# A change to a kernel

A Trainium2 kernel in raw Bass. Each change is traced through the code before it is run; then its result is given, and at the end why.

## The inputs

From the reference program:

~~~python
kernel_name = 'mk_xattn_ffn_d1_seqx_r8_74f95d'
~~~

The reference program's inputs, by name, type and shape:

~~~text
x: float32 [4, 256, 256]
itok_BxS_13_99985: int32 [4, 256]
ctx_2048: float32 [4, 256, 256]
L0_ffn_router_w: float32 [16, 256]
L0_ffn_e_bias: float32 [16]
L0_ffn_gate_up_proj: float32 [16, 192, 256]
L0_ffn_down_proj: float32 [16, 256, 96]
L0_ffn_shared_gate_w: float32 [96, 256]
L0_ffn_shared_up_w: float32 [96, 256]
L0_ffn_shared_down_w: float32 [256, 96]
~~~

## The kernel

This version passes the check below. Parts that the changes do not touch are left out, as marked.

~~~python
from contextlib import ExitStack
import concourse.bass as bass
from concourse import mybir
F32 = mybir.dt.float32
F32R = mybir.dt.float32r
I32 = mybir.dt.int32
U8 = mybir.dt.uint8
BF16 = mybir.dt.bfloat16
ALU = mybir.AluOpType
ACT = mybir.ActivationFunctionType
AX = mybir.AxisListType
P = 128
TOKENS = 1024
D = 256
KC = D // P
HALF = 512
HALVES = TOKENS // HALF
TT = HALF // P
E1 = 4
VOCAB = 12500
PER_EXPERT = VOCAB // E1
EPS = 1e-5
E2 = 16
TOP = 4
I = 96
CH = E2 * I // P
ITEMS = CH + 1
RW = I
SHK = P + I
SH = KC * SHK
CW = 2 * KC * P
GU = SH + CH * CW
WARM_UP = 20
LAG = 2
SENTINEL = -3.0e38
MARK = 3.0e38
STAGE = 1024
SLOTS = 4
GROUP = 32
BY_MATMUL = 2
GROUPS = BY_MATMUL * P // GROUP
SPREADS = 4
RING = HALVES * KC
NORMS = 2 * HALVES
BY_VECTOR = ((0, 2), (0, 2), (0, 1), (0, 2))
def weight_pieces():
    pieces = [("ctx", e * KC * D, KC * D) for e in range(E1)]
    pieces += [("gu", 0, SH), ("gu", SH, STAGE), ("wd0", 0, D)]
    for c in range(0, CH, STAGE // D):
        pieces += [("wd", c * D, STAGE)]
        pieces += [("gu", SH + at * CW, STAGE) for at in range(c + 2, min(c + 6, CH), STAGE // CW)]
    return pieces
def build(nc, x_d, xt_d, ids_d, ctx_d, bias_d, gu_d, wd0_d, wd_d, consts_d, out_d):
# ... lines 54 to 56 left out
    with ExitStack() as ctx:
        def sb(name, shape, dt=F32):
            return ctx.enter_context(nc.sbuf_tensor(name, shape, dt))
        def sem(name):
            return ctx.enter_context(nc.semaphore(name))
        x = sb("x", [P, HALVES * TT, D])
        xt = sb("xt", [P, KC, TOKENS])
        stage = sb("stage", [P, SLOTS, STAGE])
        ctx_hi = sb("ctx_hi", [P, E1, KC, D], F32R)
        ctx_lo = sb("ctx_lo", [P, E1, KC, D], F32R)
        gu_hi = sb("gu_hi", [P, GU], F32R)
        gu_lo = sb("gu_lo", [P, GU], F32R)
        wd_hi = sb("wd_hi", [P, ITEMS, D], F32R)
        wd_lo = sb("wd_lo", [P, ITEMS, D], F32R)
        consts_sb = sb("consts_sb", [P, P + E2 + GROUPS])
        pick_rows = sb("pick_rows", [P, GROUPS, GROUP], F32R)
        warm = sb("warm", [P, HALF], BF16)
        ids = sb("ids", [P, TOKENS], I32)
        beyond = sb("beyond", [P, E1 - 1, TOKENS], U8)
        stats = sb("stats", [P, TT, 6])
        meanvar = sb("meanvar", [P, NORMS, TT, 2])
        vareps = sb("vareps", [P, NORMS, TT])
        rstd = sb("rstd", [P, NORMS, TT])
        shift = sb("shift", [P, NORMS, TT])
        power = sb("power", [P, TT])
        xn = sb("xn", [P, TT, D])
        xn_hi = sb("xn_hi", [P, HALVES, KC, HALF], F32R)
        xn_lo = sb("xn_lo", [P, HALVES, KC, HALF], F32R)
        act_sb = sb("act_sb", [P, 2, HALF])
        prod = sb("prod", [P, 2, HALF])
        hid = sb("hid", [P, 2, HALF])
        h_hi = sb("h_hi", [P, RING + 1, HALF], F32R)
        h_lo = sb("h_lo", [P, RING + 1, HALF], F32R)
        logits = sb("logits", [P, HALF])
        bias = sb("bias", [P, E2])
        scores = sb("scores", [P, TT, E2])
        biased = sb("biased", [P, TT, E2 + 4])
        best = sb("best", [P, TT, 8])
        marked = sb("marked", [P, TT, E2 + 4])
        weight = sb("weight", [P, TT, E2])
        wsum = sb("wsum", [P, TT])
        wsume = sb("wsume", [P, TT])
        winv = sb("winv", [P, TT])
        comb_parts = sb("comb_parts", [P, TT, 3 * E2], F32R)
        combt = sb("combt", [P, HALF], F32R)
        comb_row = sb("comb_row", [P, HALVES, HALF])
        comb_d = nc.dram_tensor("comb_d", (HALVES, E2, HALF), F32, kind="Internal").ap()
        bank = [ctx.enter_context(nc.psum_tensor(f"bank{n}", [P, HALF], F32)) for n in range(8)]
# ... lines 105 to 114 left out
        rows_out, rows_copied = [sem(f"rows_out{h}") for h in range(HALVES)], sem("rows_copied")
        combt_zero, pick_rows_set, x1_copied = sem("combt_zero"), sem("pick_rows_set"), sem("x1_copied")
        dstep = sem("dstep")
        varied, powered, shifted = sem("varied"), sem("powered"), sem("shifted")
        normed_v, normed_a = sem("normed_v"), sem("normed_a")
        x1_turned = sem("x1_turned")
        side_done = sem("side_done")
        xhi_done, xlo_done = sem("xhi_done"), sem("xlo_done")
        z_done, z_first, z_silu, h1_done = sem("z_done"), sem("z_first"), sem("z_silu"), sem("h1_done")
        h1_high = sem("h1_high")
        z_picked = sem("z_picked")
        x1_done = sem("x1_done")
        rw_done, logits_done, scored, combined, combt_done = sem("rw_done"), sem("logits_done"), sem("scored"), sem("combined"), sem("combt_done")
        gate_done, up_done, silu_done, prod_done = sem("gate_done"), sem("up_done"), sem("silu_done"), sem("prod_done")
        hid_done, hhi_done, hlo_done, down_done = sem("hid_done"), sem("hhi_done"), sem("hlo_done"), sem("down_done")
        acc_done, out_ready = sem("acc_done"), sem("out_ready")
        early = 8
        items = [(0, c) for c in range(early + 1)] + [(1, 0)]
        items += [(0, c) for c in range(early + 1, ITEMS)] + [(1, c) for c in range(1, ITEMS)]
        N = len(items)
        place = {item: g for g, item in enumerate(items)}
        side_order = [("n1", 0, 0, 4), ("n1", 0, 1, 5), ("n1", 1, 0, 4), ("n1", 1, 1, 5),
                      ("n2", 0, 0, 4), ("n2", 0, 1, 5), ("router", 0, 0, 5)]
        for g in range(1, N):
            if g == 1:
                side_order += [("combt", 0, 0, 4)]
            if g <= BY_MATMUL:
                side_order += [("spread", *items[g], 4 + g % 2)]
            if g == BY_MATMUL:
                side_order += [("x1", 1, 0, 5), ("x1", 1, 1, 4)]
            if g == place[1, 0] - 2:
                side_order += [("n2", 1, 0, 4), ("n2", 1, 1, 5)]
            if g == place[1, 0] + 1:
                side_order += [("router", 1, 0, 5)]
            if g == place[1, 1] - 1:
                side_order += [("combt", 1, 0, 5)]
        side_at = {u[:3]: n for n, u in enumerate(side_order)}
        def wait_side_read(eng, b, n):
            before = [u for u in side_order[:n] if u[3] == b]
            if not before:
                return
            what, h, k, _ = before[-1]
            if what in ("n1", "n2"):
                count = (HALVES * KC if what == "n2" else 0) + h * KC + k + 1
                eng.wait_ge(xhi_done, count)
                eng.wait_ge(xlo_done, count)
            elif what == "x1":
                eng.wait_ge(x1_copied, k + 1)
            elif what == "spread":
                eng.wait_ge(prod_done, routed(place[h, k]))
            elif what == "router":
                eng.wait_ge(scored, h + 1)
            else:
                eng.wait_ge(rows_copied, h + 1)
        ring_order = [("z", n, e) for n in range(6) for e in range(E1)]
        ring_order += [("z", 6, 0), ("z", 6, 1), ("x1", 0, 0), ("x1", 0, 1), ("z", 6, 2), ("z", 6, 3)]
        ring_order += [("z", 7, 0), ("z", 7, 1), ("gate", 0, 0), ("up", 0, 0), ("z", 7, 2), ("z", 7, 3)]
        ring_at = {u: n for n, u in enumerate(ring_order)}
        def ring_bank(what, n, e):
            return first_ring[ring_at[what, n, e] % len(first_ring)]
        def wait_ring_read(eng, what, n, e):
            at = ring_at[what, n, e] - len(first_ring)
            if at < 0:
                return
            what, n, e = ring_order[at]
            if what == "z" and e == 0:
                eng.wait_ge(z_first, n + 1)
            elif what == "z":
                eng.wait_ge(z_picked, n * (E1 - 1) + e)
            elif what == "x1":
                eng.wait_ge(normed_v, (HALVES + 1) * TT // 2)
                eng.wait_ge(normed_a, (HALVES + 1) * TT // 2)
        def side_bank(what, h, c):
            return bank[side_order[side_at[what, h, c]][3]]
        def widths(c):
            return I if c == 0 else P
        def gu_cols(c, k, up):
            if c == 0:
                at = k * SHK + up * P
                return slice(at, at + I)
            at = SH + (c - 1) * CW + (k * 2 + up) * P
            return slice(at, at + P)
        def outs(h):
            last = h == HALVES - 1
            parts = [2 if last and k == KC - 1 else 1 for k in range(KC)]
            return [(k, slice(n * HALF // parts[k], (n + 1) * HALF // parts[k])) for k in range(KC) for n in range(parts[k])]
        def parts_of_chunk(c):
            at = (c - 1) * P
            return [(max(e * I, at) - at, min((e + 1) * I, at + P) - at, e)
                    for e in range(at // I, (at + P - 1) // I + 1)]
        def by_dma(g):
            return routed(g) - 1 - BY_MATMUL
        def spread(n):
            if n % SPREADS < 2:
                return x[:, 0:TT].rearrange("p t d -> p (t d)")[:, n % SPREADS * HALF:(n % SPREADS + 1) * HALF]
            return ids[:, (n % SPREADS - 2) * HALF:(n % SPREADS - 1) * HALF].bitcast(F32)
        def gu_piece(c):
            return piece_at["gu", 0 if c == 0 else SH + (c - 1) * CW // STAGE * STAGE]
        def wd_piece(c):
            return piece_at["wd0", 0] if c == 0 else piece_at["wd", (c - 1) * D // STAGE * STAGE]
        mixes = [(layer, h, m) for layer in (1, 2) for h in range(HALVES) for m in range(KC)]
        mixed = {mix: n for n, mix in enumerate(mixes)}
        def wait_mixed(eng, n):
            layer, h, m = mixes[n]
            eng.wait_ge(h1_done if layer == 1 else x1_done, h * KC + m + 1)
# ... lines 220 to 226 left out
        def routed(g):
            return sum(c > 0 for _, c in items[:g + 1])
        def wait_down(eng, g):
            h, c = items[g]
            if c == ITEMS - 1:
                eng.wait_ge(acc_done, (h + 1) * KC)
            else:
                eng.wait_ge(down_done, downs.index(g) + 1 - h)
        def gate_bank(g):
            return work[2 * ((g + 1) % 2)]
        def up_bank(g):
            return work[2 * ((g + 1) % 2) + 1]
# ... lines 239 to 253 left out
        def tile_to_norm(n, t):
            if n != HALVES:
                return x[:, n % HALVES * TT + t]
            at = t % (TT // KC) * D
            return ring_bank("x1", 0, t // (TT // KC))[:, at:at + D]
        def wait_normed(eng, n, t):
            mine = t in BY_VECTOR[n]
            before = sum((u in BY_VECTOR[n]) == mine for u in range(t))
            eng.wait_ge(normed_v if mine else normed_a, n * TT // 2 + before + 1)
        block = ctx.enter_context(nc.Block())
        @block.sync
        def _(sp):
            def load_piece(n):
                if n >= SLOTS:
                    sp.wait_ge(w_hi, n - SLOTS + 1)
                    sp.wait_ge(w_lo, n - SLOTS + 1)
                dram, st, _, _ = piece_aps(n)
                sp.dma_start(st, dram).then_inc(slot_in[n % SLOTS], 16)
            sp.dma_start(x[:, 0:TT // 2], x_d[:, 0:TT // 2]).then_inc(x_in[0], 16)
            sp.dma_start(x[:, TT // 2:TT], x_d[:, TT // 2:TT]).then_inc(x_in[1], 16)
            load_piece(0)
            sp.dma_start(consts_sb[:], consts_d).then_inc(consts_in, 16)
            for n in range(1, SLOTS):
                load_piece(n)
            sp.dma_start(x[:, TT:], x_d[:, TT:]).then_inc(x_in[2], 16)
            sp.dma_start(ids[:], ids_d.partition_broadcast(P)).then_inc(ids_in, 16)
            sp.dma_start(xt[:], xt_d).then_inc(xt_in, 16)
            sp.dma_start(bias[:], bias_d.partition_broadcast(P)).then_inc(bias_in, 16)
            for n in range(SLOTS, len(pieces) - 2):
                load_piece(n)
            def write_output(h):
                for n, (k, t) in enumerate(outs(h)):
                    sp.wait_ge(out_ready, h * KC + n + 1)
                    s = slice(h * HALF + t.start, h * HALF + t.stop)
                    sp.dma_start(out_d[:, k, s], xt[:, k, s]).then_inc(out_written, 16)
            def write_rows(h):
                sp.wait_ge(rows_copied, h + 1)
                sp.dma_start(comb_d[h], comb_row[2 * E2:3 * E2, h]).then_inc(rows_out[h], 16)
                sp.wait_ge(rows_out[h], 16)
            def spread_rows(g):
                h, c = items[g]
                n = by_dma(g)
                if n >= SPREADS:
                    sp.wait_ge(prod_done, n + BY_MATMUL - SPREADS + 1)
                for first, last, e in parts_of_chunk(c):
                    sp.dma_start(spread(n)[first:last],
                                 comb_d[h, e].partition_broadcast(last - first)).then_inc(spread_in[n % SPREADS], 16)
            write_rows(0)
            for g in range(BY_MATMUL + 1, N):
                if g == place[1, 1]:
                    write_rows(1)
                if items[g][1] > 0:
                    spread_rows(g)
                if g in (4, 6):
                    load_piece(len(pieces) - 2 + (g == 6))
                if g == place[1, SPREADS]:
                    write_output(0)
            write_output(1)
            sp.wait_ge(out_written, 16 * sum(len(outs(h)) for h in range(HALVES)))
        @block.gpsimd
        def _(pool):
            nc.gpsimd.memset(warm[:], 0.0).then_inc(warm_set, 1)
            nc.gpsimd.memset(power[:], -0.5).then_inc(consts, 1)
            nc.gpsimd.memset(biased[:, :, E2:], SENTINEL).then_inc(consts, 1)
            pool.wait_ge(consts, 2)
            def low_part(n):
                pool.wait_ge(w_hi, n + 1)
                pool.wait_ge(slot_in[n % SLOTS], 16 * (n // SLOTS + 1))
                _, st, hi, lo = piece_aps(n)
                if pieces[n][2] < STAGE:
                    nc.gpsimd.tensor_tensor(lo, st, hi.bitcast(F32), ALU.subtract).then_inc(w_lo, 1)
                    return
                for part in range(2):
                    s = slice(part * STAGE // 2, (part + 1) * STAGE // 2)
                    ins = nc.gpsimd.tensor_tensor(lo[:, s], st[:, s], hi[:, s].bitcast(F32), ALU.subtract)
                ins.then_inc(w_lo, 1)
            def rstd_of(n, count, cols=slice(0, TT)):
                pool.wait_ge(varied, count)
                nc.gpsimd.tensor_tensor(rstd[:, n, cols], vareps[:, n, cols], power[:, cols], ALU.pow).then_inc(powered, 1)
            nc.gpsimd.memset(combt[:].bitcast(F32), 0.0).then_inc(combt_zero, 1)
            rstd_of(0, 1, slice(0, TT // 2))
            rstd_of(0, 2, slice(TT // 2, TT))
            for n in range(E1):
                low_part(n)
            rstd_of(1, 3)
            pool.wait_ge(consts_in, 16)
            nc.gpsimd.tensor_copy(pick_rows[:], consts_sb[:, P + E2:].unsqueeze(2).to_broadcast([P, GROUPS, GROUP])).then_inc(pick_rows_set, 1)
            for n in range(E1, early_pieces):
                low_part(n)
            rstd_of(2, 4)
            low_part(early_pieces)
            low_part(early_pieces + 1)
            rstd_of(3, 5)
            for n in range(early_pieces + 2, len(pieces)):
                low_part(n)
        @block.scalar
        def _(act):
            def high_part(n):
                act.wait_ge(slot_in[n % SLOTS], 16 * (n // SLOTS + 1))
                _, st, hi, _ = piece_aps(n)
                nc.scalar.activation(hi, st, ACT.Copy).then_inc(w_hi, 1)
            def x_high(what, h, k):
                act.wait_ge(side_done, side_at[what, h, k] + 1)
                if what == "n2":
                    act.wait_ge(z_done, (mixed[1, h, KC - 1] + 1) * E1)
                nc.scalar.activation(xn_hi[:, h, k], side_bank(what, h, k)[:], ACT.Copy).then_inc(xhi_done, 1)
            def first_z(n):
                act.wait_ge(z_done, n * E1 + 1)
                if n >= 2:
                    wait_mixed(act, n - 2)
                nc.scalar.activation(prod[:, n % 2], ring_bank("z", n, 0)[:], ACT.Copy).then_inc(z_first, 1)
            def apply_norm(n, tiles=range(TT)):
                act.wait_ge(shifted, n + 2 if n > 0 or tiles[0] > 0 else 1)
                if n > 0:
                    what, hh = [("n1", 0), ("n1", 1), ("n2", 0)][n - 1]
                    act.wait_ge(side_done, side_at[what, hh, 1] + 1)
                for t in tiles:
                    if t not in BY_VECTOR[n]:
                        nc.scalar.activation(xn[:, t], tile_to_norm(n, t), ACT.Identity, bias=shift[:, n, t:t + 1],
                                             scale=rstd[:, n, t:t + 1]).then_inc(normed_a, 1)
            def silu_z(n):
                act.wait_ge(z_picked, (n + 1) * (E1 - 1))
                if n >= 2:
                    wait_mixed(act, n - 2)
                nc.scalar.activation(act_sb[:, n % 2], prod[:, n % 2], ACT.Silu).then_inc(z_silu, 1)
            def score(h):
                nc.scalar.preload_act_table(ACT.Sigmoid)
                act.wait_ge(side_done, side_at["router", h, 0] + 1)
                if h:
                    act.wait_ge(combined, h)
                nc.scalar.activation(scores[:].rearrange("p t e -> p (t e)"),
                                     side_bank("router", h, 0)[:, 0:TT * E2], ACT.Sigmoid).then_inc(scored, 1)
                nc.scalar.preload_act_table(ACT.Silu)
            def combine_rows(h):
                act.wait_ge(combt_zero, 1)
                act.wait_ge(side_done, side_at["combt", h, 0] + 1)
                if h == 0:
                    nc.scalar.activation(combt[0:2 * E2], side_bank("combt", h, 0)[0:2 * E2, :], ACT.Copy).then_inc(combt_done, 1)
                nc.scalar.activation(comb_row[2 * E2:3 * E2, h], side_bank("combt", h, 0)[2 * E2:3 * E2, :], ACT.Copy).then_inc(rows_copied, 1)
            def copy_x1(h):
                act.wait_ge(normed_v, HALVES * TT // 2)
                for pair in range(KC):
                    act.wait_ge(side_done, side_at["x1", h, pair] + 1)
                    at = h * TT + pair * (TT // KC)
                    nc.scalar.activation(x[:, at:at + TT // KC].rearrange("p t d -> p (t d)"),
                                         side_bank("x1", h, pair)[:], ACT.Copy).then_inc(x1_copied, 1)
            def router_logits(h):
                act.wait_ge(gate_done, place[h, 0] + 1)
                if h:
                    act.wait_ge(side_done, side_at["router", h - 1, 0] + 1)
                nc.scalar.activation(logits[RW:, :], gate_bank(place[h, 0])[RW:, :], ACT.Copy).then_inc(logits_done, 1)
            def silu_gate(g):
                w = widths(items[g][1])
                act.wait_ge(gate_done, g + 1)
                if g >= 2:
                    act.wait_ge(hid_done, g - 1)
                else:
                    act.wait_ge(h1_done, HALVES * KC)
                nc.scalar.activation(act_sb[0:w, g % 2], gate_bank(g)[0:w, :], ACT.Silu).then_inc(silu_done, 1)
            def hid_high(g):
                w = widths(items[g][1])
                act.wait_ge(hid_done, g + 1)
                if g in former:
                    wait_down(act, former[g])
                elif g < RING:
                    act.wait_ge(z_done, (mixed[2, g // KC, KC - 1] + 1) * E1)
                nc.scalar.activation(h_hi[0:w, slot[g]], hid[0:w, g % 2], ACT.Copy).then_inc(hhi_done, 1)
            nc.scalar.preload_act_table(ACT.Silu)
            apply_norm(0, range(TT // 2))
# ... lines 423 to 452 left out
            router_logits(0)
            silu_gate(0)
            score(0)
            hid_high(0)
            late_pieces = {1: 9, 2: 10, 3: 11, 5: 12, 6: 13, 7: 14}
            for g in range(1, N):
                if g == place[1, 0] - 1:
                    x_high("n2", 1, 0)
                    x_high("n2", 1, 1)
                if g == place[1, 0] + 2:
                    score(1)
                if g == place[1, 0]:
                    router_logits(1)
                if g == BY_MATMUL + 1:
                    copy_x1(1)
                silu_gate(g)
                if g == 1:
                    combine_rows(0)
                if g in late_pieces:
                    high_part(late_pieces[g])
                if g == place[1, 1] - 1:
                    combine_rows(1)
                hid_high(g)
                if g == 5:
                    apply_norm(3)
        @block.vector
        def _(dve):
            steps = [0]
            def step(ins):
                steps[0] += 1
                ins.then_inc(dstep, 1)
                return steps[0]
            def tile_stats(n, t):
                if n > HALVES:
                    dve.wait_ge(x1_copied, t // (TT // KC) + 1)
                elif n == HALVES:
                    dve.wait_ge(x1_turned, t // (TT // KC) + 1)
                step(nc.vector.bn_stats(stats[:, t], tile_to_norm(n, t)))
            def layer_norm_vars(n, tiles=range(TT)):
                dve.wait_ge(dstep, steps[0])
                for t in tiles:
                    step(nc.vector.bn_aggr(meanvar[:, n, t], stats[:, t]))
                dve.wait_ge(dstep, steps[0])
                s = slice(tiles[0], tiles[-1] + 1)
                nc.vector.tensor_scalar(vareps[:, n, s], meanvar[:, n, s, 1], EPS, None, ALU.add).then_inc(varied, 1)
            def layer_norm_apply(n, tiles=range(TT)):
                dve.wait_ge(powered, n + 2 if n > 0 or tiles[0] > 0 else 1)
                s = slice(tiles[0], tiles[-1] + 1)
                nc.vector.scalar_tensor_tensor(out=shift[:, n, s], in0=meanvar[:, n, s, 0], scalar=-1.0, in1=rstd[:, n, s],
                                               op0=ALU.mult, op1=ALU.mult).then_inc(shifted, 1)
                if n > 0:
                    what, hh = [("n1", 0), ("n1", 1), ("n2", 0)][n - 1]
                    dve.wait_ge(side_done, side_at[what, hh, 1] + 1)
                for t in tiles:
                    if t in BY_VECTOR[n]:
                        nc.vector.tensor_scalar(xn[:, t], tile_to_norm(n, t), meanvar[:, n, t, 0:1], rstd[:, n, t:t + 1],
                                                ALU.subtract, ALU.mult).then_inc(normed_v, 1)
            def x_low(what, h, k):
                n = (HALVES * KC if what == "n2" else 0) + h * KC + k
                dve.wait_ge(xhi_done, n + 1)
                dve.wait_ge(side_done, side_at[what, h, k] + 1)
                nc.vector.tensor_tensor(xn_lo[:, h, k], side_bank(what, h, k)[:], xn_hi[:, h, k].bitcast(F32),
                                        ALU.subtract).then_inc(xlo_done, 1)
            def thresholds(h, experts=range(1, E1)):
                dve.wait_ge(ids_in, 16)
                for e in experts:
                    last = step(nc.vector.tensor_scalar(beyond[:, e - 1, h * HALF:(h + 1) * HALF],
                                                        ids[:, h * HALF:(h + 1) * HALF],
                                                        float(e * PER_EXPERT), None, ALU.is_ge))
                return last
            def pick(n, masked, experts=range(1, E1)):
                h = mixes[n][1]
                dve.wait_ge(z_first, n + 1)
                dve.wait_ge(dstep, masked)
                for e in experts:
                    dve.wait_ge(z_done, n * E1 + e + 1)
                    if e > 1:
                        dve.wait_ge(z_picked, n * (E1 - 1) + e - 1)
                    nc.vector.copy_predicated(prod[:, n % 2], beyond[:, e - 1, h * HALF:(h + 1) * HALF],
                                              ring_bank("z", n, e)[:]).then_inc(z_picked, 1)
            def hidden_1(n):
                _, h, m = mixes[n]
                b = h * KC + m
                dve.wait_ge(z_silu, b + 1)
                last = step(nc.vector.tensor_tensor(hid[:, b % 2], act_sb[:, n % 2], prod[:, n % 2], ALU.mult))
                dve.wait_ge(dstep, last)
                nc.vector.tensor_scalar(h_hi[:, b], hid[:, b % 2], 1.0, None, ALU.mult).then_inc(h1_high, 1)
                dve.wait_ge(h1_high, b + 1)
                nc.vector.tensor_tensor(h_lo[:, b], hid[:, b % 2], h_hi[:, b].bitcast(F32),
                                        ALU.subtract).then_inc(h1_done, 1)
            def add_block_1(n):
                _, h, m = mixes[n]
                dve.wait_ge(xt_in, 16)
                dve.wait_ge(z_picked, (n + 1) * (E1 - 1))
                o = xt[:, m, h * HALF:(h + 1) * HALF]
                nc.vector.tensor_tensor(o, prod[:, n % 2], o, ALU.add).then_inc(x1_done, 1)
            def router_low_rows():
                n = gu_piece(0)
                dve.wait_ge(w_hi, n + 1)
                dve.wait_ge(w_lo, n + 1)
                hi, lo = (w[:, 0:SH].rearrange("p (k c) -> p k c", k=KC) for w in (gu_hi, gu_lo))
                nc.vector.tensor_copy(hi[:, :, RW + E2:RW + 2 * E2], lo[:, :, RW:RW + E2].bitcast(F32)).then_inc(rw_done, 1)
            def mark_best(h):
                dve.wait_ge(scored, h + 1)
                dve.wait_ge(consts, 2)
                dve.wait_ge(bias_in, 16)
                last = step(nc.vector.tensor_tensor(
                    biased[:, :, 0:E2], scores[:], bias[:].unsqueeze(1).to_broadcast([P, TT, E2]), ALU.add))
                dve.wait_ge(dstep, last)
                for t in range(TT):
                    last = step(nc.vector.max(best[:, t], biased[:, t, 0:E2]))
                dve.wait_ge(dstep, last)
                last = step(nc.vector.memset(best[:, :, TOP:], SENTINEL))
                dve.wait_ge(dstep, last)
                for t in range(TT):
                    last = step(nc.vector.match_replace(marked[:, t], best[:, t], biased[:, t], MARK))
                return last
            def normalise_scores(h, marks):
                if h:
                    dve.wait_ge(side_done, side_at["combt", h - 1, 0] + 1)
                dve.wait_ge(dstep, marks)
                last = step(nc.vector.scalar_tensor_tensor(out=weight[:], in0=marked[:, :, 0:E2], scalar=MARK, in1=scores[:],
                                                           op0=ALU.is_equal, op1=ALU.mult))
                dve.wait_ge(dstep, last)
                last = step(nc.vector.tensor_reduce(wsum[:], weight[:], AX.X, ALU.add))
                dve.wait_ge(dstep, last)
                last = step(nc.vector.tensor_scalar(wsume[:], wsum[:], 1e-20, None, ALU.add))
                dve.wait_ge(dstep, last)
                last = step(nc.vector.reciprocal(winv[:], wsume[:]))
                dve.wait_ge(dstep, last)
                high, low = comb_parts[:, :, 0:E2], comb_parts[:, :, E2:2 * E2]
                comb = comb_parts[:, :, 2 * E2:].bitcast(F32)
                last = step(nc.vector.tensor_tensor(comb, weight[:], winv[:].unsqueeze(2).to_broadcast([P, TT, E2]), ALU.mult))
                dve.wait_ge(dstep, last)
                last = step(nc.vector.tensor_copy(high, comb))
                dve.wait_ge(dstep, last)
                nc.vector.tensor_tensor(low, comb, high.bitcast(F32), ALU.subtract).then_inc(combined, 1)
            def product(g):
                if items[g][1] == 0:
                    return
                dve.wait_ge(silu_done, g + 1)
                n = by_dma(g)
                if n < 0:
                    dve.wait_ge(side_done, side_at["spread", *items[g]] + 1)
                    rows = side_bank("spread", *items[g])[:]
                else:
                    dve.wait_ge(spread_in[n % SPREADS], 16 * sum(
                        len(parts_of_chunk(items[m][1])) for m in range(1, g + 1)
                        if items[m][1] > 0 and by_dma(m) >= 0 and by_dma(m) % SPREADS == n % SPREADS))
                    rows = spread(n)
                if g < 2:
                    dve.wait_ge(x1_done, HALVES * KC)
                nc.vector.tensor_tensor(prod[:, g % 2], act_sb[:, g % 2], rows, ALU.mult).then_inc(prod_done, 1)
            def hidden_2(g):
                w = widths(items[g][1])
                if items[g][1] == 0:
                    dve.wait_ge(silu_done, g + 1)
                else:
                    dve.wait_ge(prod_done, routed(g))
                dve.wait_ge(up_done, g + 1)
                if g >= 2:
                    dve.wait_ge(hhi_done, g - 1)
                src = (act_sb if items[g][1] == 0 else prod)[0:w, g % 2]
                nc.vector.tensor_tensor(hid[0:w, g % 2], src, up_bank(g)[0:w, :], ALU.mult).then_inc(hid_done, 1)
            def hid_low(g):
                w = widths(items[g][1])
                dve.wait_ge(hhi_done, g + 1)
                nc.vector.tensor_tensor(h_lo[0:w, slot[g]], hid[0:w, g % 2], h_hi[0:w, slot[g]].bitcast(F32),
                                        ALU.subtract).then_inc(hlo_done, 1)
            def output(h):
                for n, (k, t) in enumerate(outs(h)):
                    dve.wait_ge(acc_done, h * KC + k + 1)
                    o = xt[:, k, h * HALF + t.start:h * HALF + t.stop]
                    nc.vector.tensor_tensor(o, acc[k][:, t], o, ALU.add).then_inc(out_ready, 1)
# ... lines 627 to 661 left out
            layer_norm_vars(2)
            pick(6, masked[1], [2])
            layer_norm_apply(2)
            pick(6, masked[1], [3])
            add_block_1(6)
            x_low("n2", 0, 0)
            x_low("n2", 0, 1)
            pick(7, masked[1], [1])
            hidden_2(0)
            marks = mark_best(0)
            normalise_scores(0, marks)
            hid_low(0)
            pick(7, masked[1], [2, 3])
            add_block_1(7)
            for g in range(1, N):
                if g == place[1, 0] - 1:
                    x_low("n2", 1, 0)
                    x_low("n2", 1, 1)
                product(g)
                if g == place[1, 0] + 2:
                    marks = mark_best(1)
                hidden_2(g)
                if g == place[1, 1] + 1:
                    output(0)
                hid_low(g)
                if g == 3:
                    for t in range(TT):
                        tile_stats(3, t)
                    layer_norm_vars(3)
                if g == 5:
                    layer_norm_apply(3)
                if g == place[1, 0] + 2:
                    normalise_scores(1, marks)
            output(1)
        @block.tensor
        def _(pe):
            def side_wait(what, h, c):
                u = side_at[what, h, c]
                b = side_order[u][3]
                wait_side_read(pe, b, u)
                return bank[b]
            def norm_transposes(what, n, h):
                banks = [side_wait(what, h, k) for k in range(KC)]
                for t in range(TT):
                    wait_normed(pe, n, t)
                    for k in range(KC):
                        ins = nc.tensor.transpose(banks[k][:, t * P:(t + 1) * P], xn[:, t, k * P:(k + 1) * P],
                                                  consts_sb[:, 0:P])
                        if t == TT - 1:
                            ins.then_inc(side_done, 1)
            def x1_transposes(h, pair):
                pe.wait_ge(x1_done, (h + 1) * KC)
# ... lines 714 to 718 left out
                for t in range(TT // KC):
                    at = h * HALF + (pair * (TT // KC) + t) * P
                    for k in range(KC):
                        ins = nc.tensor.transpose(b[:, t * D + k * P:t * D + (k + 1) * P], xt[:, k, at:at + P],
                                                  consts_sb[:, 0:P])
                ins.then_inc(x1_turned if h == 0 else side_done, 1)
            def mix(n, between={}):
                layer, h, m = mixes[n]
# ... lines 727 to 731 left out
                def operands(k, low):
                    if layer == 1:
                        pe.wait_ge(xlo_done if low else xhi_done, h * KC + k + 1)
                    else:
                        pe.wait_ge(h1_done if low else h1_high, h * KC + k + 1)
                def term(e, k, a, b, start=False, stop=False):
                    return nc.tensor.matmul(ring_bank("z", n, e)[:], (ctx_hi, ctx_lo)[a][:, e, k, f], parts[k][b],
                                            start=start, stop=stop)
                for e in range(E1):
# ... lines 741 to 743 left out
                    for k in range(KC):
# ... lines 745 to 748 left out
                            pe.wait_ge(w_lo, e + 1)
                        term(e, k, 1, 0)
                        if e == 0:
                            operands(k, True)
                        ins = term(e, k, 0, 1, stop=(k == KC - 1))
                    ins.then_inc(z_done, 1)
                    if e in between:
                        between[e]()
            def router(h):
                pe.wait_ge(logits_done, h + 1)
                b = side_wait("router", h, 0)
                for t in range(TT):
                    ins = nc.tensor.matmul(b[:, t * E2:(t + 1) * E2], logits[RW:, t * P:(t + 1) * P],
                                           consts_sb[RW:, P:P + E2], start=True, stop=True)
                ins.then_inc(side_done, 1)
            def combine_transposes(h):
                pe.wait_ge(combined, h + 1)
                b = side_wait("combt", h, 0)
                for t in range(TT):
                    ins = nc.tensor.transpose(b[0:3 * E2, t * P:(t + 1) * P], comb_parts[:, t].bitcast(F32), consts_sb[:, 0:P])
                ins.then_inc(side_done, 1)
            def spread_weights(g):
                h, c = items[g]
                pe.wait_ge(pick_rows_set, 1)
                pe.wait_ge(combt_done, h + 1)
                b = side_wait("spread", h, c)
                rows = pick_rows[:, (c - 1) * P // GROUP:c * P // GROUP].rearrange("p g r -> p (g r)")
                nc.tensor.matmul(b[:], rows, combt[:], start=True, stop=True).then_inc(side_done, 1)
            def gate_or_up(g, up):
                h, c = items[g]
# ... lines 779 to 785 left out
                if g == 0:
                    wait_ring_read(pe, "up" if up else "gate", 0, 0)
                elif g == 1 and not up:
                    pe.wait_ge(z_first, len(mixes))
# ... lines 790 to 812 left out
            def down(g, outputs=range(KC)):
                h, c = items[g]
                w = widths(c)
                if h == 0:
                    n = wd_piece(c)
                    pe.wait_ge(w_hi, n + 1)
                    pe.wait_ge(w_lo, n + 1)
                if g == 0:
                    pe.wait_ge(z_picked, len(mixes) * (E1 - 1))
                elif c == 0:
                    pe.wait_ge(out_ready, h * KC)
                hi, lo = h_hi[0:w, slot[g]], h_lo[0:w, slot[g]]
                for k in outputs:
                    cols = slice(k * P, (k + 1) * P)
                    pe.wait_ge(hhi_done, g + 1)
                    nc.tensor.matmul(acc[k][:], wd_lo[0:w, c, cols], hi, start=(c == 0), stop=False)
                    nc.tensor.matmul(acc[k][:], wd_hi[0:w, c, cols], hi, start=False, stop=False)
                    pe.wait_ge(hlo_done, g + 1)
                    ins = nc.tensor.matmul(acc[k][:], wd_hi[0:w, c, cols], lo, start=False, stop=(c == ITEMS - 1))
                    if c == ITEMS - 1:
                        ins.then_inc(acc_done, 1)
                if c < ITEMS - 1 and KC - 1 in outputs:
                    ins.then_inc(down_done, 1)
            pe.wait_ge(warm_set, 1)
            for _ in range(WARM_UP):
# ... lines 838 to 847 left out
            for g in range(1, N):
                gate_or_up(g, False)
                if g == 1:
                    combine_transposes(0)
                gate_or_up(g, True)
                if g <= BY_MATMUL:
                    spread_weights(g)
                if g == place[1, 0] - 2:
                    norm_transposes("n2", 3, 1)
                if g == place[1, 0] + 1:
                    router(1)
                if g == place[1, 1] - 1:
                    combine_transposes(1)
                if g >= LAG and downs_at[g - LAG]:
                    for n in downs_at[g - LAG]:
                        down(n)
                if g == BY_MATMUL:
                    x1_transposes(1, 0)
                    x1_transposes(1, 1)
            for k in range(KC):
                for n in range(N - LAG, N):
                    down(n, [k])
def kernel(**inputs):
# ... lines 871 to 877 left out
    def feature_major(*mats):
        return np.stack([m.T.reshape(KC, P, m.shape[0]).transpose(1, 0, 2) for m in mats], axis=2)
    router = a["L0_ffn_router_w"]
# ... lines 881 to 883 left out
    chosen = np.zeros((P, GROUPS))
    for part in range(2):
        chosen[part * E2 + np.arange(GROUPS) * GROUP // I, np.arange(GROUPS)] = 1.0
    arrays = {
        "x_d": a["x"].reshape(HALVES * TT, P, D).transpose(1, 0, 2),
        "xt_d": a["x"].reshape(TOKENS, KC, P).transpose(2, 1, 0),
        "ids_d": ids,
        "ctx_d": a["ctx_2048"].transpose(2, 0, 1).reshape(KC, P, E1, D).transpose(1, 2, 0, 3),
        "bias_d": a["L0_ffn_e_bias"],
        "gu_d": np.concatenate([shared.reshape(P, SH), routed], axis=1),
        "wd0_d": a["L0_ffn_shared_down_w"].T,
        "wd_d": dp.transpose(0, 2, 1).reshape(CH, P, D).transpose(1, 0, 2).reshape(P, CH * D),
        "consts_d": np.concatenate([np.eye(P), np.tile(np.eye(E2), (P // E2, 1)), chosen], axis=1).astype(np.float32),
    }
    arrays = {k: np.ascontiguousarray(v) for k, v in arrays.items()}
    nc = bacc.Bacc("TRN2", target_bir_lowering=False, num_devices=1)
    aps = [nc.dram_tensor(k, v.shape, mybir.dt.from_np(v.dtype), kind="ExternalInput").ap() for k, v in arrays.items()]
    out = nc.dram_tensor("out_d", (P, KC, TOKENS), F32, kind="ExternalOutput").ap()
    build(nc, *aps, out)
    r = run_bass_kernel_spmd(nc, [arrays], core_ids=[0])
    got = r.results[0]["out_d"]
    return np.ascontiguousarray(got.transpose(1, 0, 2).reshape(D, TOKENS).T).reshape(a["x"].shape)
~~~

## The check

Each version is built for the chip and then run in the instruction-level simulator with its race detector on. The run must end, and the outputs must be finite and agree with the reference within bounds. A version can fail by a data race, a semaphore race, a deadlock, NaN or inf, wrong values, a read of memory that it has not written, or a refusal by the build. The simulator fills memory that was never written with NaN and refuses most reads of bytes that still belong to an earlier tile. The race detector takes semaphore waits and drains, with what follows from them, as order. Queue order serves between TensorE's matmuls and transposes, except in the row-tile case below; on another engine it does not order a compute instruction's write after an earlier compute instruction's read, whatever the distance. It also counts as data races, when nothing orders them, two engines on one PSUM bank and 32-partition quadrant, reads included; two matmuls from different row tiles of one tiling mode into one bank and quadrant; and two Pool instructions in which different Q7 cores both read or both write the same 16 partitions, the cores being counted from each operand's start partition. A wait on an engine's compute instruction covers its earlier compute instructions. Most reads of SBUF or PSUM bytes last written under another tensor's name are refused, padding included.

## Change 1, to the kernel above

~~~diff
--- before.py
+++ after.py
@@ -37,6 +37,8 @@
 STAGE = 1024
 SLOTS = 4
 GROUP = 32
+LANES = 32
+LANES_BY = HALF // LANES
 BY_MATMUL = 2
 GROUPS = BY_MATMUL * P // GROUP
 SPREADS = 4
@@ -68,7 +70,7 @@
         gu_lo = sb("gu_lo", [P, GU], F32R)
         wd_hi = sb("wd_hi", [P, ITEMS, D], F32R)
         wd_lo = sb("wd_lo", [P, ITEMS, D], F32R)
-        consts_sb = sb("consts_sb", [P, P + E2 + GROUPS])
+        consts_sb = sb("consts_sb", [P, P + GROUPS])
         pick_rows = sb("pick_rows", [P, GROUPS, GROUP], F32R)
         warm = sb("warm", [P, HALF], BF16)
         ids = sb("ids", [P, TOKENS], I32)
@@ -88,6 +90,15 @@
         h_hi = sb("h_hi", [P, RING + 1, HALF], F32R)
         h_lo = sb("h_lo", [P, RING + 1, HALF], F32R)
         logits = sb("logits", [P, HALF])
+        logit = sb("logit", [P, TT, E2])
+        laned = sb("laned", [P, LANES_BY, E2])
+        scores_l = sb("scores_l", [P, LANES_BY, E2])
+        biased_l = sb("biased_l", [P, LANES_BY, E2 + 4])
+        best_l = sb("best_l", [P, LANES_BY, 8])
+        marked_l = sb("marked_l", [P, LANES_BY, E2 + 4])
+        weight_l = sb("weight_l", [P, LANES_BY, E2])
+        sums_l = sb("sums_l", [P, 3, LANES_BY])
+        comb_l = sb("comb_l", [P, LANES_BY, LANES])
         bias = sb("bias", [P, E2])
         scores = sb("scores", [P, TT, E2])
         biased = sb("biased", [P, TT, E2 + 4])
@@ -124,6 +135,7 @@
         h1_high = sem("h1_high")
         z_picked = sem("z_picked")
         x1_done = sem("x1_done")
+        logits_zero, logit_summed = sem("logits_zero"), sem("logit_summed")
         rw_done, logits_done, scored, combined, combt_done = sem("rw_done"), sem("logits_done"), sem("scored"), sem("combined"), sem("combt_done")
         gate_done, up_done, silu_done, prod_done = sem("gate_done"), sem("up_done"), sem("silu_done"), sem("prod_done")
         hid_done, hhi_done, hlo_done, down_done = sem("hid_done"), sem("hhi_done"), sem("hlo_done"), sem("down_done")
@@ -144,10 +156,6 @@
                 side_order += [("x1", 1, 0, 5), ("x1", 1, 1, 4)]
             if g == place[1, 0] - 2:
                 side_order += [("n2", 1, 0, 4), ("n2", 1, 1, 5)]
-            if g == place[1, 0] + 1:
-                side_order += [("router", 1, 0, 5)]
-            if g == place[1, 1] - 1:
-                side_order += [("combt", 1, 0, 5)]
         side_at = {u[:3]: n for n, u in enumerate(side_order)}
         def wait_side_read(eng, b, n):
             before = [u for u in side_order[:n] if u[3] == b]
@@ -163,7 +171,7 @@
             elif what == "spread":
                 eng.wait_ge(prod_done, routed(place[h, k]))
             elif what == "router":
-                eng.wait_ge(scored, h + 1)
+                eng.wait_ge(logit_summed, h + 1)
             else:
                 eng.wait_ge(rows_copied, h + 1)
         ring_order = [("z", n, e) for n in range(6) for e in range(E1)]
@@ -288,7 +296,7 @@
                     sp.dma_start(out_d[:, k, s], xt[:, k, s]).then_inc(out_written, 16)
             def write_rows(h):
                 sp.wait_ge(rows_copied, h + 1)
-                sp.dma_start(comb_d[h], comb_row[2 * E2:3 * E2, h]).then_inc(rows_out[h], 16)
+                sp.dma_start(comb_d[h], comb_row[RW:RW + E2, h] if h else comb_row[2 * E2:3 * E2, h]).then_inc(rows_out[h], 16)
                 sp.wait_ge(rows_out[h], 16)
             def spread_rows(g):
                 h, c = items[g]
@@ -330,6 +338,9 @@
             def rstd_of(n, count, cols=slice(0, TT)):
                 pool.wait_ge(varied, count)
                 nc.gpsimd.tensor_tensor(rstd[:, n, cols], vareps[:, n, cols], power[:, cols], ALU.pow).then_inc(powered, 1)
+            nc.gpsimd.memset(logits[:], 0.0).then_inc(logits_zero, 1)
+            nc.gpsimd.memset(biased_l[:, :, E2:], SENTINEL).then_inc(logits_zero, 1)
+            nc.gpsimd.memset(comb_l[:], 0.0).then_inc(logits_zero, 1)
             nc.gpsimd.memset(combt[:].bitcast(F32), 0.0).then_inc(combt_zero, 1)
             rstd_of(0, 1, slice(0, TT // 2))
             rstd_of(0, 2, slice(TT // 2, TT))
@@ -337,7 +348,7 @@
                 low_part(n)
             rstd_of(1, 3)
             pool.wait_ge(consts_in, 16)
-            nc.gpsimd.tensor_copy(pick_rows[:], consts_sb[:, P + E2:].unsqueeze(2).to_broadcast([P, GROUPS, GROUP])).then_inc(pick_rows_set, 1)
+            nc.gpsimd.tensor_copy(pick_rows[:], consts_sb[:, P:].unsqueeze(2).to_broadcast([P, GROUPS, GROUP])).then_inc(pick_rows_set, 1)
             for n in range(E1, early_pieces):
                 low_part(n)
             rstd_of(2, 4)
@@ -378,17 +389,16 @@
                 nc.scalar.activation(act_sb[:, n % 2], prod[:, n % 2], ACT.Silu).then_inc(z_silu, 1)
             def score(h):
                 nc.scalar.preload_act_table(ACT.Sigmoid)
-                act.wait_ge(side_done, side_at["router", h, 0] + 1)
+                act.wait_ge(logit_summed, h + 1)
                 if h:
-                    act.wait_ge(combined, h)
-                nc.scalar.activation(scores[:].rearrange("p t e -> p (t e)"),
-                                     side_bank("router", h, 0)[:, 0:TT * E2], ACT.Sigmoid).then_inc(scored, 1)
+                    nc.scalar.activation(scores_l[RW:], laned[RW:], ACT.Sigmoid).then_inc(scored, 1)
+                else:
+                    nc.scalar.activation(scores[:], logit[:], ACT.Sigmoid).then_inc(scored, 1)
                 nc.scalar.preload_act_table(ACT.Silu)
             def combine_rows(h):
                 act.wait_ge(combt_zero, 1)
                 act.wait_ge(side_done, side_at["combt", h, 0] + 1)
-                if h == 0:
-                    nc.scalar.activation(combt[0:2 * E2], side_bank("combt", h, 0)[0:2 * E2, :], ACT.Copy).then_inc(combt_done, 1)
+                nc.scalar.activation(combt[0:2 * E2], side_bank("combt", h, 0)[0:2 * E2, :], ACT.Copy).then_inc(combt_done, 1)
                 nc.scalar.activation(comb_row[2 * E2:3 * E2, h], side_bank("combt", h, 0)[2 * E2:3 * E2, :], ACT.Copy).then_inc(rows_copied, 1)
             def copy_x1(h):
                 act.wait_ge(normed_v, HALVES * TT // 2)
@@ -398,9 +408,10 @@
                     nc.scalar.activation(x[:, at:at + TT // KC].rearrange("p t d -> p (t d)"),
                                          side_bank("x1", h, pair)[:], ACT.Copy).then_inc(x1_copied, 1)
             def router_logits(h):
+                act.wait_ge(logits_zero, 1)
                 act.wait_ge(gate_done, place[h, 0] + 1)
                 if h:
-                    act.wait_ge(side_done, side_at["router", h - 1, 0] + 1)
+                    act.wait_ge(side_done, side_at["router", 0, 0] + 1)
                 nc.scalar.activation(logits[RW:, :], gate_bank(place[h, 0])[RW:, :], ACT.Copy).then_inc(logits_done, 1)
             def silu_gate(g):
                 w = widths(items[g][1])
@@ -459,7 +470,7 @@
                 if g == place[1, 0] - 1:
                     x_high("n2", 1, 0)
                     x_high("n2", 1, 1)
-                if g == place[1, 0] + 2:
+                if g == place[1, 0] + 1:
                     score(1)
                 if g == place[1, 0]:
                     router_logits(1)
@@ -470,8 +481,6 @@
                     combine_rows(0)
                 if g in late_pieces:
                     high_part(late_pieces[g])
-                if g == place[1, 1] - 1:
-                    combine_rows(1)
                 hid_high(g)
                 if g == 5:
                     apply_norm(3)
@@ -552,6 +561,50 @@
                 dve.wait_ge(w_lo, n + 1)
                 hi, lo = (w[:, 0:SH].rearrange("p (k c) -> p k c", k=KC) for w in (gu_hi, gu_lo))
                 nc.vector.tensor_copy(hi[:, :, RW + E2:RW + 2 * E2], lo[:, :, RW:RW + E2].bitcast(F32)).then_inc(rw_done, 1)
+            def sum_logits():
+                dve.wait_ge(side_done, side_at["router", 0, 0] + 1)
+                parts = side_bank("router", 0, 0)[:].rearrange("p (t c) -> p t c", c=P)
+                step(nc.vector.tensor_copy(logit[:], parts[:, :, RW:RW + E2]))
+                dve.wait_ge(dstep, steps[0])
+                nc.vector.tensor_tensor(logit[:], parts[:, :, RW + E2:], logit[:], ALU.add).then_inc(logit_summed, 1)
+            def lane_logits():
+                dve.wait_ge(logits_done, HALVES)
+                dve.wait_ge(rows_out[0], 16)
+                step(nc.vector.transpose(comb_row[RW:, 0], logits[RW:, :]))
+                dve.wait_ge(dstep, steps[0])
+                parts = comb_row[RW:, 0].rearrange("p (b r) -> p b r", r=LANES)
+                nc.vector.tensor_tensor(laned[RW:], parts[:, :, 0:E2], parts[:, :, E2:], ALU.add).then_inc(logit_summed, 1)
+            def lane_best():
+                dve.wait_ge(scored, HALVES)
+                dve.wait_ge(logits_zero, 3)
+                last = step(nc.vector.tensor_tensor(
+                    biased_l[RW:, :, 0:E2], scores_l[RW:], bias[RW:].unsqueeze(1).to_broadcast([LANES, LANES_BY, E2]), ALU.add))
+                dve.wait_ge(dstep, last)
+                for b in range(LANES_BY):
+                    last = step(nc.vector.max(best_l[RW:, b], biased_l[RW:, b, 0:E2]))
+                dve.wait_ge(dstep, last)
+                return step(nc.vector.memset(best_l[RW:, :, TOP:], SENTINEL))
+            def lane_marks(best_set):
+                dve.wait_ge(dstep, best_set)
+                for b in range(LANES_BY):
+                    last = step(nc.vector.match_replace(marked_l[RW:, b], best_l[RW:, b], biased_l[RW:, b], MARK))
+                return last
+            def lane_rows(marks):
+                total, shifted_total, inverse = (sums_l[RW:, n] for n in range(3))
+                dve.wait_ge(dstep, marks)
+                last = step(nc.vector.scalar_tensor_tensor(out=weight_l[RW:], in0=marked_l[RW:, :, 0:E2], scalar=MARK,
+                                                           in1=scores_l[RW:], op0=ALU.is_equal, op1=ALU.mult))
+                dve.wait_ge(dstep, last)
+                last = step(nc.vector.tensor_reduce(total, weight_l[RW:], AX.X, ALU.add))
+                dve.wait_ge(dstep, last)
+                last = step(nc.vector.tensor_scalar(shifted_total, total, 1e-20, None, ALU.add))
+                dve.wait_ge(dstep, last)
+                last = step(nc.vector.reciprocal(inverse, shifted_total))
+                dve.wait_ge(dstep, last)
+                last = step(nc.vector.tensor_tensor(comb_l[RW:, :, 0:E2], weight_l[RW:],
+                                                    inverse.unsqueeze(2).to_broadcast([LANES, LANES_BY, E2]), ALU.mult))
+                dve.wait_ge(dstep, last)
+                nc.vector.transpose(comb_row[RW:, 1], comb_l[RW:].rearrange("p b r -> p (b r)")).then_inc(rows_copied, 1)
             def mark_best(h):
                 dve.wait_ge(scored, h + 1)
                 dve.wait_ge(consts, 2)
@@ -668,6 +721,7 @@
             x_low("n2", 0, 1)
             pick(7, masked[1], [1])
             hidden_2(0)
+            sum_logits()
             marks = mark_best(0)
             normalise_scores(0, marks)
             hid_low(0)
@@ -678,9 +732,15 @@
                     x_low("n2", 1, 0)
                     x_low("n2", 1, 1)
                 product(g)
+                hidden_2(g)
+                if g == place[1, 0]:
+                    lane_logits()
+                if g == place[1, 0] + 1:
+                    best_set = lane_best()
                 if g == place[1, 0] + 2:
-                    marks = mark_best(1)
-                hidden_2(g)
+                    marks = lane_marks(best_set)
+                if g == place[1, 0] + 3:
+                    lane_rows(marks)
                 if g == place[1, 1] + 1:
                     output(0)
                 hid_low(g)
@@ -690,8 +750,6 @@
                     layer_norm_vars(3)
                 if g == 5:
                     layer_norm_apply(3)
-                if g == place[1, 0] + 2:
-                    normalise_scores(1, marks)
             output(1)
         @block.tensor
         def _(pe):
@@ -755,11 +813,11 @@
                     if e in between:
                         between[e]()
             def router(h):
+                pe.wait_ge(logits_zero, 1)
                 pe.wait_ge(logits_done, h + 1)
                 b = side_wait("router", h, 0)
                 for t in range(TT):
-                    ins = nc.tensor.matmul(b[:, t * E2:(t + 1) * E2], logits[RW:, t * P:(t + 1) * P],
-                                           consts_sb[RW:, P:P + E2], start=True, stop=True)
+                    ins = nc.tensor.transpose(b[:, t * P:(t + 1) * P], logits[:, t * P:(t + 1) * P], consts_sb[:, 0:P])
                 ins.then_inc(side_done, 1)
             def combine_transposes(h):
                 pe.wait_ge(combined, h + 1)
@@ -854,10 +912,6 @@
                     spread_weights(g)
                 if g == place[1, 0] - 2:
                     norm_transposes("n2", 3, 1)
-                if g == place[1, 0] + 1:
-                    router(1)
-                if g == place[1, 1] - 1:
-                    combine_transposes(1)
                 if g >= LAG and downs_at[g - LAG]:
                     for n in downs_at[g - LAG]:
                         down(n)
@@ -893,7 +947,7 @@
         "gu_d": np.concatenate([shared.reshape(P, SH), routed], axis=1),
         "wd0_d": a["L0_ffn_shared_down_w"].T,
         "wd_d": dp.transpose(0, 2, 1).reshape(CH, P, D).transpose(1, 0, 2).reshape(P, CH * D),
-        "consts_d": np.concatenate([np.eye(P), np.tile(np.eye(E2), (P // E2, 1)), chosen], axis=1).astype(np.float32),
+        "consts_d": np.concatenate([np.eye(P), chosen], axis=1).astype(np.float32),
     }
     arrays = {k: np.ascontiguousarray(v) for k, v in arrays.items()}
     nc = bacc.Bacc("TRN2", target_bir_lowering=False, num_devices=1)
~~~

### Trace

1. The diff, hunk by hunk.
- Constants: `LANES` = 32, `LANES_BY` = 512/32 = 16.
- `consts_sb` shrinks from 152 to 136 columns.
- Nine SBUF tensors are added: `logit`, `laned`, `scores_l`, `biased_l`, `best_l`, `marked_l`, `weight_l`, `sums_l`, `comb_l`.
- Semaphores `logits_zero` and `logit_summed` are added.
- `side_order` loses router 1 and combt 1; the router's bank release becomes `logit_summed`.
- SP: `comb_d[1]` now comes from `comb_row[96:112, 1]`.
- Pool: memsets of `logits`, `biased_l[:, :, 16:]`, `comb_l`; `pick_rows` reads `consts_sb[:, P:]`.
- ACT: `score` reads SBUF; `combine_rows(1)` is gone; `router_logits` waits `logits_zero`; `score(1)` moves from g = 11 to g = 10.
- DVE: `sum_logits`, `lane_logits`, `lane_best`, `lane_marks`, `lane_rows` are added; the second-half `mark_best` and `normalise_scores` calls go.
- PE: `router` becomes four transposes; `router(1)` and `combine_transposes(1)` go.
- Host: `consts_d` loses the tiled identity.

2. Indices. CH = 16*96/128 = 12 and ITEMS = 13. `items` holds (0,0..8) at 0..8, (1,0) at 9, (0,9..12) at 10..13, (1,1) at 14. So `place[1, 0]` = 9 and `place[1, 1]` = 14. The lane stages run at g = 9, 10, 11, 12.

3. Space. Old bytes per partition: x, xt, stage 32768; ctx 16384 (49152); gu with GU = 448+12*512 = 6592 gives 52736 (101888); wd 26624 (128512); consts 608, pick_rows 1024, warm 1024, ids 4096, beyond 3072 (138336); stats to power 432 (138768); xn 4096, xn_hi/lo 16384 (159248); act_sb, prod, hid 12288 (171536); h_hi/lo 20480 (192016); logits 2048; bias to winv 1392; comb_parts 768, combt 2048, comb_row 4096 (202368). The additions are 256+1024+1024+1280+512+1280+1024+192+2048 = 8640, less 64 of consts: 210944. The Trainium skill gives about 208 KiB usable, 212992 bytes. About 2 KB remain, less a few dozen bytes of rounding. On the printed allocations it fits.

4. Half 0 logits. Are rows 0..95 of `logits` defined when PE transposes all 128? Pool runs `memset(logits[:], 0.0).then_inc(logits_zero, 1)`; ACT waits it before writing `logits[RW:]`, and PE waits both `logits_zero` and `logits_done`. The zeros add nothing non-finite to the transpose. Each transpose fills `b[:, t*P:(t+1)*P]`, fp32, 4*128 = 512 columns, exactly a bank. `consts_sb[:, 0:P]` is still the identity. `parts[:, :, 96:112]` holds the high-weight rows and `112:` the low-weight rows; their sum is what the old tiled identity formed.

5. `sum_logits` legality. The copy has one PSUM input; the add has one PSUM input and `logit` from SBUF. The in-place add follows `dve.wait_ge(dstep, steps[0])`. Shapes are [128, 4, 16] throughout. Bank 5 is next written by spread (0,1), for which `wait_side_read` gives `logit_summed` >= 1, incremented by the last DVE read of the bank. That closes the bank.

6. Does ACT now waiting on DVE make a cycle? ACT: `silu_gate(0)`, `score(0)` (wants `logit_summed` 1), `hid_high(0)`. DVE: `pick(7, masked[1], [1])`, `hidden_2(0)` (wants `silu_done` 1 and `up_done` 1), `sum_logits`, then `mark_best(0)` (wants `scored` 1). In `ring_order`, z 7,1 and up 0 precede z 7,2, and neither uses hid_high(0). The call of `router(0)` and the body of `gate_or_up` are partly left out. The old ACT order already required router(0) before anything that needs hid_high(0). The printed lines show no cycle.

7. Side numbering. Does removing two entries break `side_done`? The removed units were the last entries, after n2 of half 1 at g = 7; their PE calls vanish too. No remaining caller looks up router 1 or combt 1: `router_logits(1)` uses router 0, and `combine_rows`, `normalise_scores` and `combine_transposes` run for half 0 only. Counts agree.

8. `logits` for half 1. ACT overwrites rows 96.. after waiting router 0's `side_done`, so PE's reads are over. DVE reads them after `logits_done` 2. Removing `router(1)` also removes that call's own PE wait for `logits_done` 2 before later gate writes. The copy stands before `silu_gate(9)` on ACT, so a PE wait reached through `silu_done` 10 covers it; the exact reuse line in `gate_or_up` is left out. `hidden_2(9)` waits `silu_done` 10 as well, so `hid_done` 10 carries the same order.

9. Layout of the lane transpose. The Trainium skill says the DVE transposes 32x32 blocks independently. `logits[RW:]` is [32, 512], 16 blocks; block b leaves token 32b+p on partition 96+p, column 32b+r. Viewed as [p, b, r], r = 0..15 is high and 16..31 low, so `laned[p, b, e]` is token 32b+p. Spot check: token 70 is b = 2, p = 6. Back: `comb_l` block b, column e goes to partition 96+e, column 32b+p, and token 70 returns to column 70. Partitions 96..111 are experts 0..15, exactly the DMA's `RW:RW+E2`. The skill does not say which element sizes this transpose takes; nothing printed forbids fp32.

10. Initialisation of lane tensors. `biased_l` columns 16..19 and `comb_l` columns 16..31 come from Pool; `lane_best` waits `logits_zero` 3, ahead of its write and of the later `comb_l` write and transpose on the same queue. `bias` was waited in `mark_best(0)`. Every operand starts at partition 96, so pairs of SBUF inputs share a quadrant.

11. DVE dependencies, 16 trips. Trip b = 0 writes `best_l[RW:, 0]`, b = 7 the eighth, b = 15 the last; `wait_ge(dstep, last)` precedes the sentinel memset of columns 4..7. `lane_marks` waits `best_set`, and `lane_rows` waits `marks`. Each of reduce, add, reciprocal, multiply, transpose is preceded by a `dstep` wait. `sums_l[RW:, n]` is [32, 16], fitting the reduction of [32, 16, 16]. No lane tensor is written again after a read.

12. `score(1)`. ACT at g = 10 waits `logit_summed` 2, issued by DVE at g = 9 after `hidden_2(9)`. DVE then wants `hhi_done` 10 from `hid_high(9)`, earlier on ACT. `product(10)` wants `silu_done` 11, after score(1), but `lane_logits` precedes it. No loop. `lane_best` waits `scored` 2.

13. Two engines increment `rows_copied`: ACT once, DVE once. Could DVE's increment satisfy SP's wait for 1? `lane_logits` waits `rows_out[0]` >= 16, whose DMA follows that SP wait, and `lane_rows` comes later on DVE. PE's wait for 1 (bank 4, spread (0,2), g = 2) precedes `up_done` 13, which `hidden_2(12)` waits before `lane_rows`. SP's wait for 2 needs both. No ambiguous increment. `logit_summed` and `logits_zero` each have one incrementing engine.

14. Output rows. SP reaches `write_rows(1)` at g = 14 and waits for `rows_copied` 2 from DVE g = 12; `product(12)` and `product(13)` had their DMAs issued at SP's g = 12 and 13. `comb_row[96:, 1]` and `[96:, 0]` are disjoint from half 0's partitions 32..47. No deadlock. The Pool memsets touch separate tensors, all from partition 0, and sit before any blocking rstd wait.

15. Forecast: a pass. The riskiest new access is `lane_rows` incrementing `rows_copied` from DVE; `dve.wait_ge(rows_out[0], 16)` closes it. Residual risks are the roughly 2 KB space margin, the fp32 block transpose, and the left-out bank-reuse wait.

Verdict before the run: it passes the check (chance of passing: 86 in 100).

### Result

The version passed the check. It also gave the right result on a Trainium2 chip.

## Why change 1 passed

A near version failed with a data race:

~~~text
RaceCondition: Serialization hazard (Pool instruction with Q7 core 0 writing SBUF partitions 96-111 then Pool instruction with Q7 core 6 writing SBUF partitions 96-111): the earlier instruction is Pool instruction #10 and engine Pool is only synchronized with Pool instructions through #7 when the current instruction issues; two Q7 cores both reading, or both writing, the same 16 SBUF partitions at the same time can corrupt data and hang the Pool engine (seen on trn2 hardware). Make the Pool engine wait for the earlier instruction's completion before it issues the current one.
Earlier instruction:
[cut]
~~~

From that version to this one:

~~~diff
--- before.py
+++ after.py
@@ -339,7 +339,7 @@
                 pool.wait_ge(varied, count)
                 nc.gpsimd.tensor_tensor(rstd[:, n, cols], vareps[:, n, cols], power[:, cols], ALU.pow).then_inc(powered, 1)
-            nc.gpsimd.memset(logits[0:RW, :], 0.0).then_inc(logits_zero, 1)
-            nc.gpsimd.memset(biased_l[RW:, :, E2:], SENTINEL).then_inc(logits_zero, 1)
-            nc.gpsimd.memset(comb_l[RW:], 0.0).then_inc(logits_zero, 1)
+            nc.gpsimd.memset(logits[:], 0.0).then_inc(logits_zero, 1)
+            nc.gpsimd.memset(biased_l[:, :, E2:], SENTINEL).then_inc(logits_zero, 1)
+            nc.gpsimd.memset(comb_l[:], 0.0).then_inc(logits_zero, 1)
             nc.gpsimd.memset(combt[:].bitcast(F32), 0.0).then_inc(combt_zero, 1)
             rstd_of(0, 1, slice(0, TT // 2))
@@ -409,4 +409,5 @@
                                          side_bank("x1", h, pair)[:], ACT.Copy).then_inc(x1_copied, 1)
             def router_logits(h):
+                act.wait_ge(logits_zero, 1)
                 act.wait_ge(gate_done, place[h, 0] + 1)
                 if h:
~~~

The fragile place is the Pool memsets. The deciding rule comes from the message and the check: two Pool instructions in which different Q7 cores write the same 16 partitions need the Pool engine to wait between them, with cores counted from the operand's start partition.

In the near version `memset(biased_l[RW:, :, E2:], SENTINEL)` and `memset(comb_l[RW:], 0.0)` start at partition 96, so core 0 writes 96-111. `memset(combt[:].bitcast(F32), 0.0)` follows from partition 0 with no wait, and there core 6 writes 96-111. The message names core 0, then core 6; the pair is likely `comb_l` and `combt`, since the instruction texts are cut.

The passing version writes `biased_l[:, :, E2:]` and `comb_l[:]`, so each 16-partition group stays with one core throughout these memsets. The separate tensors gave no protection: the hazard is on partitions.

Widening `logits[0:RW, :]` to `logits[:]` makes Pool write rows 96 and up, which ACT later fills. The added `act.wait_ge(logits_zero, 1)` orders that copy after the memset, which is the first to increment `logits_zero`. Full memsets without this wait: not run.

The trace in hindsight. The forecast was right. Step 14's "all from partition 0" states the deciding fact, and step 4 closes the ACT-after-Pool write of `logits`. But step 14 never names the rule on cores, and step 15 ranks the `rows_copied` increment as riskiest instead. The space total recounts to 210944 bytes, and the half-1 lane stages to g = 9 through 12. Steps 6 and 8 rest partly on left-out lines. The run settles the doubts of step 15 on the space margin, the fp32 block transpose and bank reuse for this build, and the correct chip result supports the transpose.

To carry over. When a change adds Pool instructions with no wait between them, count the Q7 cores from each operand's start partition, even across different tensors. If a memset is widened for this, check that the other engine's later write of the added rows waits for it.
